# A change to a kernel

A Trainium2 kernel in raw Bass. Each change is traced through the code before it is run; then its result is given, and at the end why.

## The inputs

From the reference program:

~~~python
kernel_name = 'mk_hybrid_d1_jaxref_r8_1a0f43'
~~~

The reference program's inputs, by name, type and shape:

~~~text
L0_attn_a_x: float32 [2, 1024, 256]
L0_attn_a_Wq: float32 [256, 256]
L0_attn_a_Wk: float32 [256, 256]
L0_attn_a_Wv: float32 [256, 256]
L0_attn_a_Wo: float32 [256, 256]
L0_attn_b_attn_norm_w: float32 [256]
L0_attn_b_Wq: float32 [256, 256]
L0_attn_b_Wk: float32 [256, 256]
L0_attn_b_Wv: float32 [256, 256]
L0_attn_b_conv_q: float32 [256, 4]
L0_attn_b_conv_k: float32 [256, 4]
L0_attn_b_conv_v: float32 [256, 4]
L0_attn_b_Wbeta: float32 [32, 256]
L0_attn_b_out_norm_w: float32 [256]
L0_attn_b_Wout: float32 [256, 256]
L0_attn_b_mlp_norm_w: float32 [256]
L0_attn_b_Wgate: float32 [704, 256]
L0_attn_b_Wup: float32 [704, 256]
L0_attn_b_Wdown: float32 [256, 704]
L0_ffn_w_up_q: int32 [1024, 256]
L0_ffn_w_up_scale: float32 [1024, 4]
L0_ffn_b_up: float32 [1024]
L0_ffn_w_up_lora_a: float32 [256, 16]
L0_ffn_w_up_lora_b: float32 [16, 1024]
L0_ffn_w_down_q: int32 [256, 1024]
L0_ffn_w_down_scale: float32 [256, 16]
L0_ffn_b_down: float32 [256]
L0_ffn_w_down_lora_a: float32 [1024, 16]
L0_ffn_w_down_lora_b: float32 [16, 256]
~~~

## The kernel

This version passes the check below. Parts that the changes do not touch are left out, as marked.

~~~python
import concourse.bass as bass
from concourse import mybir
from contextlib import ExitStack
F32 = mybir.dt.float32
BF16 = mybir.dt.bfloat16
I32 = mybir.dt.int32
ACT = mybir.ActivationFunctionType
ALU = mybir.AluOpType
AX = mybir.AxisListType
B, T, D = 2, 1024, 256
H, DK = 32, 8
W = 128
NB = T // W
BT = B * W
KT = D // 128
HH = D // 128
HPH = H // HH
FF = 1024
FT = FF // 128
RANK = 16
QBLK = 64
INTER = 704
IT = (INTER + 127) // 128
TAPS = 4
C = 4
NC_ = W // C
VH = 2
VR = DK // VH
# ... lines 29 to 36 left out
LOG_EXP_SET = "natural_log_exp_and_others"
LN_EPS, RMS_EPS, L2_MIN2 = 1e-5, 1e-6, 1e-24
HALF = FT // 2
SUB = 32
# ... lines 41 to 46 left out
def layer_program(nc, a):
    with ExitStack() as ctx:
        def sb(name, shape, dt=F32):
            return ctx.enter_context(nc.sbuf_tensor(name, shape, dt))
        def sem(name):
            return ctx.enter_context(nc.semaphore(name))
        q_pieces = nc.dram_tensor("q_pieces", (NB, 3, HH, 128, B, W), BF16, kind="Internal").ap()
        k_pieces = nc.dram_tensor("k_pieces", (3, HH, 128, B, W + T), BF16, kind="Internal").ap()
# ... lines 55 to 58 left out
        ident = sb("ident", [128, 128])
        ones = sb("ones", [128, 128])
        head_sum = sb("head_sum", [128, 128])
        to_lanes = sb("to_lanes", [128, B * HH, 128])
        edge_mask_f = sb("edge_mask_f", [128, 2 * SUB])
        tri_mask_f = sb("tri_mask_f", [128, 2 * W])
        identb = sb("identb", [128, 128], BF16)
        edge_mask = sb("edge_mask", [128, 2 * SUB], BF16)
        tri_mask = sb("tri_mask", [128, 2 * W], BF16)
        stack_cols = sb("stack_cols", [128, 2])
        eps = sb("eps", [128, 6])
        wqkv_a = sb("wqkv_a", [128, KT, 3 * D])
        wo_a = sb("wo_a", [128, KT, D])
        wqkv_b = sb("wqkv_b", [128, KT, 3 * D])
        wbeta = sb("wbeta", [128, KT, B, 128])
        wout_b = sb("wout_b", [128, KT, D])
        wgu = sb("wgu", [128, KT, 2 * INTER])
        wdown_b = sb("wdown_b", [128, IT, D])
        norm_w = sb("norm_w", [128, 3, KT])
        conv_w = sb("conv_w", [128, 3, HH, TAPS])
        w_up = sb("w_up", [128, KT, FF])
        w_dn = sb("w_dn", [128, FT, D])
# ... lines 81 to 85 left out
        tok_c = sb("tok_c", [128, B, D])
        feat_c = sb("feat_c", [128, KT, B, W])
# ... lines 88 to 91 left out
        sq = sb("sq", [128, D])
# ... lines 93 to 100 left out
        x2 = sb("x2", [128, B, D])
        z = sb("z", [128, B, D])
        x2_c = sb("x2_c", [128, B, D])
        z_c = sb("z_c", [128, B, D])
        hid = sb("hid", [128, FT, BT])
        hid_c = sb("hid_c", [128, HALF, BT])
        sqk = sb("sqk", [128, 2, HH * BT])
        conv = sb("conv", [128, 3, HH * BT])
        pieces = conv[:].bitcast(BF16).rearrange("p s (a t) -> p (s a) t", a=2).rearrange("p (s j) t -> p s j t", s=2)
        rest = sqk
        x_next = x2
        tok_next = sqk[:, 0].rearrange("p (b d) -> p b d", b=B)
        q_stack = sb("q_stack", [128, 2, HPH, W], BF16)
        k_stack = sb("k_stack", [128, 2, HPH, 2 * W], BF16)
# ... lines 115 to 128 left out
        tm = sb("tm", [128, NC_, C, C])
        mm_ = sb("mm_", [128, C, C, NC_])
        tmp_t = sb("tmp_t", [128, NC_, C])
        k_til = sb("k_til", [128, NC_, C, DK])
        tmp_k = prodk.rearrange("p h b q c -> p (h b q c)")[:, 0:NC_ * C * DK].rearrange("p (c i k) -> p c i k", i=C, k=DK)
        lane_buf = sb("lane_buf", [128, NC_ * VR * C * (DK + 1)])
        first = lane_buf[:].rearrange("p (c v i k) -> p c v i k", v=VR, i=C, k=DK + 1)
        tmp_v = sb("tmp_v", [128, NC_, VR, C])
        u_l = sb("u_l", [128, NC_, VR, C])
        pair_l = u_l[:].rearrange("p c v i -> p (c v i)").rearrange("p (a c) -> p a c", c=NC_)
        state = sb("state", [128, NC_ + 1, VR, DK, C + 1])
        out_terms = lane_buf[:, 0:VR * W // 2 * (DK + C)].rearrange("p (v c i e) -> p v c i e", v=VR, i=C, e=DK + C)
        o_l = k_l[:].rearrange("p k t -> p (k t)")[:, 0:VR * W].rearrange("p (v c i) -> p v c i", v=VR, i=C)
        o_t = q_l[:, 0:DK // 2].rearrange("p k t -> p (k t)").rearrange("p (h b t) -> p h b t", h=HH, b=B)
        o_n = q_l[:, DK // 2:DK].rearrange("p k t -> p (k t)").rearrange("p (h b t) -> p h b t", h=HH, b=B)
        gate = probs[:, 0].rearrange("p (i t) -> p i t", i=2)
# ... lines 145 to 153 stand in the diff
        consts_cast = sem("consts_cast")
        weights_scaled = sem("weights_scaled")
        zeroed = sem("zeroed")
        pad_out = sem("pad_out")
        x_loaded = sem("x_loaded")
        x_used = sem("x_used")
        vstep = sem("vstep")
# ... lines 161 to 175 left out
        rest1 = sem("rest1")
        piece2 = sem("piece2")
        piece3 = sem("piece3")
        v_done = sem("v_done")
# ... lines 180 to 182 left out
        stack_init = sem("stack_init")
# ... lines 184 to 251 left out
        out_stored = sem("out_stored")
        inner = [(i, min(128, INTER - 128 * i)) for i in range(IT)]
        N_UNITS = B * H // 2
        STACK_DMAS = 2 * len(PIECE_PAIRS) + 1
# ... lines 256 to 262 stand in the diff
            (conv_w[:], a["conv_w"]),
            (wqkv_b[:], a["wqkv_b"].rearrange("(k p) n -> p k n", p=128)),
            (wbeta[:], a["wbeta"].rearrange("(k p) b n -> p k b n", p=128)),
            (norm_w[:], a["norm_w"]),
# ... lines 267 to 281 stand in the diff
        def terms_of(engine, cs, steps=range(C)):
            qc = q_l[:].rearrange("p k (c i) -> p i c k", i=C)
            n_c = cs.stop - cs.start
            for i in steps:
                for v in range(VR):
                    engine.tensor_tensor(out_terms[:, v, :, i, 0:DK], state[:, cs, v, :, C], qc[:, i, cs, :], ALU.mult)
                last = engine.tensor_tensor(
                    out_terms[:, :, :, i, DK:DK + C],
                    mm_[:, i, :, cs].rearrange("p j (o c) -> p o c j", o=1).broadcast_to([128, VR, n_c, C]),
                    u_l[:, cs].rearrange("p c v j -> p v c j"), ALU.mult)
# ... lines 292 to 323 stand in the diff
                sp.dma_start(x_next[:], x_v[bass.ds(n, 1)].rearrange("n p b d -> (n p) b d")).then_inc(x_loaded, 16)
            def load_residual(n):
                sp.wait_ge(x_used, n + 1)
                sp.dma_start(x_in[:], x_v[bass.ds(n, 1)].rearrange("n p b d -> (n p) b d")).then_inc(x_again, 16)
            def load_stacks(n, g):
                b, hh = divmod(g, HH)
                sp.dma_start(q_stack[MROW:MROW + 3, g % 2], a["zero_rows"]).then_inc(stacks_in[g % 2], 16)
                for r, (i, j) in enumerate(PIECE_PAIRS):
                    rows = slice(r * DK, (r + 1) * DK)
                    sp.dma_start(q_stack[rows, g % 2], q_pieces[bass.ds(n, 1), i, hh, :, b, :].rearrange(
                        "n (h d) t -> d (n h) t", d=DK)).then_inc(stacks_in[g % 2], 16)
                    sp.dma_start(k_stack[rows, g % 2], k_pieces[j, hh, :, b, bass.ds(n * W, 2 * W)].rearrange(
                        "(h d) t -> d h t", d=DK)).then_inc(stacks_in[g % 2], 16)
            def load_pad(n):
                for ring in range(2):
                    sp.dma_start(k_stack[PADROW:PADROW + 1, ring],
                                 a["pad_row"][:, n * W:(n + 2) * W].rearrange("a (o t) -> a o t", o=1)
                                 .broadcast_to([1, HPH, 2 * W])).then_inc(pad_in, 16)
            def pieces_to_dram(n):
                sp.wait_ge(piece3, n * 2 + 2)
                for p in range(3):
# ... lines 345 to 347 left out
                    for hh in range(HH):
                        sp.dma_start(k_pieces[p, hh, :, :, bass.ds(n * W + W, W)],
                                     pieces[:, 1, p, hh * BT:(hh + 1) * BT].rearrange("p (b t) -> p b t", b=B)
                                     ).then_inc(pieces_out, 16)
            def load_max(n, g):
                sp.wait_ge(m_copied, n * NG + g + 1)
                for j in range(3):
                    sp.dma_start(q_stack[MROW + j:MROW + j + 1, g % 2], m_rows[j * HPH:(j + 1) * HPH, g % 2, :]
# ... lines 356 to 364 left out
            def to_lanes_dma(n, after_c):
                sp.wait_ge(unit_ready, n * 2 + 2)
                sp.wait_ge(silu_ready, n * 3 + 3)
                for s, dst in enumerate((lane_q, lane_k, lane_v)):
                    for hh in range(HH):
                        sp.dma_start(dst[:, hh].rearrange("b p t -> p b t"),
# ... lines 371 to 375 left out
                for src, dst in ((lane_q, q_l), (lane_k, k_l)):
                    sp.dma_start(dst[:].rearrange("p k t -> p (k t)"),
                                 src.rearrange("b hh (h o d) t -> (b hh h) o (d t)", o=1, d=DK)
                                 .broadcast_to([B * H, VH, DK * W])).then_inc(lanes_in, 16)
                sp.dma_start(v_l[:].rearrange("p k t -> p (k t)"),
                             lane_v.rearrange("b hh (h v) t -> (b hh h) (v t)", v=VR)).then_inc(lanes_in, 16)
            def body(t, scan=True, following=True, front=True):
# ... lines 383 to 403 left out
                    load_residual(t + 2)
                if following:
                    to_lanes_dma(n, scan)
                if scan:
# ... lines 408 to 417 stand in the diff
            body(-1, scan=False)
            with sp.Fori(0, NB - 2) as t:
                body(t)
            body(NB - 2, front=False)
            body(NB - 1, following=False, front=False)
            sp.wait_ge(out_stored, 16 * NB + 16)
        @block.gpsimd
        def _(pool):
            pool.memset(q_stack[:], 0.0).then_inc(zeroed, 1)
            pool.memset(v_ext[:], 0.0).then_inc(gstep, 1)
            pool.wait_ge(gstep, 1)
            pool.memset(v_ext[:, :, :, :, DK:DK + 1], 1.0).then_inc(zeroed, 1)
            pool.memset(raw[:], 0.0).then_inc(zeroed, 1)
# ... lines 431 to 437 stand in the diff
                nonlocal steps
                steps += 1
                ins.then_inc(gstep, 1)
                pool.wait_ge(gstep, steps)
            def first_terms(n):
                pool.wait_ge(scanned, n + 1)
                terms_of(pool, slice(0, NC_ // 2)).then_inc(terms_ready, 1)
            def ffn_bias(n):
                pool.wait_ge(x1_ready, n + 1)
                pool.wait_ge(tok_ready, n * 3 + 2)
                for b in range(B):
                    last = pool.tensor_tensor(x1[:, b], x1[:, b], b_dn[:], ALU.add)
                last.then_inc(x1b_ready, 1)
            def residual(n):
                pool.wait_ge(y_ready, n + 1)
                pool.tensor_tensor(x2_c[:], x2_c[:], z_c[:], ALU.add).then_inc(xy_ready, 1)
            def ffn_bias_c(n):
                pool.wait_ge(tok_c_ready, n * 2 + 2)
                for b in range(B):
                    last = pool.tensor_tensor(z_c[:, b], z_c[:, b], b_dn[:], ALU.add)
                last.then_inc(x3b_ready, 1)
            def til(n):
# ... lines 460 to 462 left out
                for j in range(C):
                    for i in range(j, C):
                        dst = first[:, :, :, i, DK] if j == 0 else tmp_v[:, :, :, i]
                        last = pool.tensor_tensor(dst, tm[:, :, i, j:j + 1].broadcast_to([128, NC_, VR]),
                                                  vc[:, :, :, j], ALU.mult)
                    if j:
                        done(last)
                        last = pool.tensor_tensor(first[:, :, :, j:C, DK], first[:, :, :, j:C, DK],
                                                  tmp_v[:, :, :, j:C], ALU.add)
                    done(last)
                pool.nop().then_inc(til_ready, 1)
            def body(t, scan=True, following=True):
# ... lines 475 to 485 left out
                pool.sem_clear(gstep)
            body(-1, scan=False)
            with pool.Fori(0, NB - 2) as t:
                body(t)
            body(NB - 2)
# ... lines 491 to 500 stand in the diff
                steps += 1
                ins.then_inc(astep, 1)
                act.wait_ge(astep, steps)
            def rsqrt(dst, src, tmp, e, scale):
                done(act.activation(tmp, src, ACT.Ln, bias=eps[:, e:e + 1], scale=scale))
                return act.activation(dst, tmp, ACT.Exp, scale=-0.5)
# ... lines 507 to 521 left out
            def hold(n):
                act.wait_ge(z_ready, n + 1)
                act.wait_ge(out_stored, n * 16 + 16)
# ... lines 525 to 532 left out
            def piece_second(n):
                for s in range(2):
                    act.wait_ge(rest1, n * 2 + s + 1)
                    act.copy(pieces[:, s, 1], rest[:, s]).then_inc(piece2, 1)
            def values_out(n):
                act.wait_ge(qkv_done, n * 3 + 3)
                for b in range(B):
                    last = act.copy(v_ext[:, b, 1, :, 0:DK],
                                    bank[2][:, b * D:(b + 1) * D].rearrange("p (h d) -> p h d", d=DK))
                last.then_inc(v_done, 1)
# ... lines 543 to 581 left out
            def ffn(n, lo, hi):
                for i in range(lo, hi):
                    act.wait_ge(hid_done, n * FT + i + 1)
                    act.activation(hid[:, i, :], bank[1 + i % 2][:, 0:BT], ACT.Relu,
                                   bias=b_up[:, i:i + 1]).then_inc(hid_ready, 1)
            def norms_z(n):
# ... lines 588 to 591 left out
                rsqrt(rstd[:], lnv[:], lnt[:], 1, 1.0 / D).then_inc(sq_rstd, 1)
# ... lines 593 to 601 left out
            def silu_twice(n, s):
# ... lines 603 to 605 left out
                if s < 2:
                    act.wait_ge(silu_ready, n * 3 + s + 1)
                    act.activation(sqk[:, s], conv[:, s], ACT.Square).then_inc(sq_ready, 1)
            def l2_norms(n):
                for s in range(2):
# ... lines 611 to 613 left out
                    act.activation(sqk[:, s], sqk[:, s], ACT.Exp, scale=-0.5).then_inc(rn_ready, 1)
# ... lines 615 to 620 left out
            def output_rstd(n):
                act.wait_ge(oss_done, n + 1)
                rsqrt(rs_o[:], bank[6][:, 0:BT], rs_o[:], 1, 1.0 / D).then_inc(ors_ready, 1)
            def y_norm(n):
# ... lines 625 to 627 left out
                rsqrt(rstd_c[:], lnv_c[:], lnt_c[:], 1, 1.0 / D).then_inc(rstd_c_ready, 1)
            def gate_of(n, i):
                m = inner[i][1]
                act.wait_ge(gu_done, n * IT + i + 1)
                if i >= 2:
                    act.wait_ge(act_ready, n * IT + i - 1)
# ... lines 634 to 637 left out
            def ffn_c(n, lo, hi):
                for i in range(lo, hi):
                    act.wait_ge(hid_c_done, n * FT + i + 1)
# ... lines 641 to 644 left out
            def body(t, scan=True, following=True, front=True):
# ... lines 646 to 656 left out
                if following:
                    ffn(n, 2, FT)
# ... lines 659 to 682 left out
                if scan:
                    for i in range(2, IT):
                        gate_of(t, i)
                nc.scalar.preload_act_table_set(LOG_EXP_SET)
# ... lines 687 to 689 left out
                    norm_c(t)
                if following:
                    pairs_out(n)
                if scan:
# ... lines 694 to 708 stand in the diff
                body(t)
            body(NB - 2, front=False)
            body(NB - 1, following=False, front=False)
        AHEAD = 4
# ... lines 713 to 715 left out
        AHEAD = 4
        MAX_AT = [16 + k // PER for k in range(2 * UPG)] + [69 + k // PER for k in range(2 * UPG)]
        PIECES_AT = [(0, 18), (1, 20), (2, 71), (3, 73)]
        OUT_AT, NEXT_AT = (50, 68), (90, 98)
# ... lines 720 to 757 stand in the diff
                steps += 1
                ins.then_inc(vstep, 1)
                return steps
            def done(ins):
                dve.wait_ge(vstep, mark(ins))
            def flat(x):
                return x[:].rearrange("p b d -> p (b d)")
            def variance(src, st, m_v, ready):
                for b in range(B):
                    last = dve.bn_stats(st[:, b], src[:, b])
                done(last)
# ... lines 769 to 771 left out
            def subtract_scale(src, dst, m_v, rs, rs_sem, rs_count):
                dve.wait_ge(rs_sem, rs_count)
                for b in range(B):
                    last = dve.tensor_scalar(dst[:, b], src[:, b], m_v[:, b, 0:1], rs[:, b:b + 1],
                                             ALU.subtract, ALU.mult)
                return last
            def normalise(src, dst, st, m_v, rs, ready, rs_sem, rs_count):
                variance(src, st, m_v, ready)
                return subtract_scale(src, dst, m_v, rs, rs_sem, rs_count)
# ... lines 781 to 785 left out
            def rests_first(n):
                for s in range(2):
                    dve.wait_ge(piece1, n * 2 + s + 1)
                    dve.tensor_tensor(rest[:, s], bank[6 + s][:], pieces[:, s, 0], ALU.subtract).then_inc(rest1, 1)
# ... lines 790 to 799 left out
            def max_piece(n, g, step, before):
                nm = nmx[:, g]
                if step == 0:
                    dve.wait_ge(max_done, n * N_UNITS + (g + 1) * UPG)
                    return mark(dve.tensor_scalar(nm, mx[:, g], -1.0, None, ALU.mult))
                dve.wait_ge(vstep, before)
# ... lines 806 to 813 left out
            def out_scale(n, g):
# ... lines 815 to 818 left out
                dve.tensor_tensor(
                    tok[:, b, hh * 128:(hh + 1) * 128].rearrange("p (h d) -> p h d", d=DK), ov[:, :, 0:DK],
                    rden[:].rearrange("p (h o) -> p h o", o=1).broadcast_to([128, HPH, DK]),
                    ALU.mult).then_inc(o_scaled, 1)
            def first_residual(n):
# ... lines 824 to 826 left out
                dve.nop().then_inc(x1_ready, 1)
                normalise(x1, tok, stats, mv, rstd, vars_ready, rstd_ready, n * 2 + 1).then_inc(tok_ready, 1)
            def second_residual(n, after_c):
# ... lines 830 to 834 left out
                dve.nop().then_inc(x_used, 1)
# ... lines 836 to 843 left out
            def convolve(n, s, front):
# ... lines 845 to 847 left out
                for tap in range(TAPS):
                    for hh in range(HH):
                        src = raw[:, s, hh, :, tap:tap + W]
                        dst = conv[:, s, hh * BT:(hh + 1) * BT].rearrange("p (b t) -> p b t", b=B)
# ... lines 852 to 867 left out
            def units(n):
                for s in range(2):
                    dve.wait_ge(rn_ready, n * 2 + s + 1)
                    dve.tensor_tensor(conv[:, s], conv[:, s], sqk[:, s], ALU.mult).then_inc(unit_ready, 1)
# ... lines 872 to 897 left out
            def inverse_rows(n):
# ... lines 899 to 908 left out
                dve.nop().then_inc(tm_ready, 1)
# ... lines 910 to 939 left out
            def scan(n, lo, hi, following, front):
# ... lines 941 to 944 left out
                for c in range(lo, hi):
# ... lines 946 to 951 left out
                    dve.wait_ge(vstep, at)
# ... lines 953 to 955 left out
                    dve.wait_ge(vstep, at)
# ... lines 957 to 962 left out
                    dve.wait_ge(vstep, at)
# ... lines 964 to 966 left out
                    dve.wait_ge(vstep, at)
                    if (c + 1) * (DK + 1) >= NC_ // 2 * (DK + C) > c * (DK + 1):
                        dve.nop().then_inc(scanned, 1)
# ... lines 970 to 986 left out
            def y_of(n):
                dve.wait_ge(wout_done, n + 1)
                dve.wait_ge(held, n + 1)
                dve.tensor_tensor(flat(z_c), bank[6][:], flat(z_c), ALU.add).then_inc(y_ready, 1)
# ... lines 991 to 996 left out
            def act_of(n, i):
                m = inner[i][1]
                dve.wait_ge(gate_ready, n * IT + i + 1)
                if i == HALF:
                    dve.wait_ge(mlp_half, n + 1)
                dve.tensor_tensor(hid_c[0:m, i % HALF], bank[6 + i % 2][0:m, BT:2 * BT], gate[0:m, i % 2],
                                  ALU.mult).then_inc(act_ready, 1)
# ... lines 1004 to 1018 left out
            def body(t, has_scan=True, following=True, front=True):
# ... lines 1020 to 1032 left out
                if following:
                    out_scale(n, 3)
                    dve.wait_ge(o_scaled, n * 4 + 4)
                    dve.nop().then_inc(tok_ready, 1)
# ... lines 1037 to 1074 left out
                if has_scan:
                    for i in range(HALF, IT):
# ... lines 1077 to 1086 left out
                    inverse_head(n)
                    inverse_rows(n)
                    til_keys(n)
                    scan(n, 0, AHEAD, False, False)
# ... lines 1091 to 1100 stand in the diff
                body(t)
            body(NB - 2, front=False)
# ... lines 1103 to 1121 stand in the diff
                for k in range(KT):
                    for b in range(B):
                        at = (k * B + b) * W
                        last = pe.transpose(dst_bank[:, at:at + W], src[:, b, k * 128:(k + 1) * 128], ident[:])
# ... lines 1126 to 1136 left out
            def to_tokens(dst, src, w, tiles):
                for b in range(B):
                    for k, m in tiles:
                        last = pe.matmul(dst[:, b * D:(b + 1) * D], src[0:m, k, b * W:(b + 1) * W],
                                         w[0:m, k, :], start=(k == 0), stop=(k == tiles[-1][0]))
                return last
            def to_tokens_c(w, tiles, final):
                for b in range(B):
                    for k, m in tiles:
                        last = pe.matmul(bank[4 + b][:, 0:D], hid_c[0:m, k % HALF, b * W:(b + 1) * W],
                                         w[0:m, k, :], start=(k == 0), stop=(k == final))
                return last
            def queries_keys(n, s):
                if s == 0:
                    pe.wait_ge(feat_next, n + 1)
                for hh in range(HH):
                    for k in range(KT):
                        last = pe.matmul(bank[6 + s][:, hh * BT:(hh + 1) * BT],
                                         wqkv_a[:, k, s * D + hh * 128:s * D + (hh + 1) * 128],
                                         fc[:, k], start=(k == 0), stop=(k == KT - 1))
                last.then_inc(qkv_done, 1)
            def values_in(n, b):
                for k in range(KT):
                    last = pe.matmul(bank[2][:, b * D:(b + 1) * D], feat_c[:, k, b, :],
                                     wqkv_a[:, k, 2 * D:3 * D], start=(k == 0), stop=(k == KT - 1))
                if b == B - 1:
                    last.then_inc(qkv_done, 1)
            def scores_max(n, g, lo, hi):
                if lo == 0:
                    pe.wait_ge(stacks_in[g % 2], (n * (NG // 2) + g // 2 + 1) * 16 * STACK_DMAS)
                for v in range(lo, hi):
# ... lines 1168 to 1172 left out
                    for e in range(2):
                        pe.matmul(edges[:, :, e * W:e * W + SUB], identb[:],
                                  edge_mask[:, e * SUB:(e + 1) * SUB].rearrange("p (o s) -> p o s", o=1)
                                  .broadcast_to([128, 2, SUB]), start=(e == 0), stop=False, skip_group_check=True)
                    for hp in range(2):
                        for s in range(W // SUB):
                            last = pe.matmul(pb[s * SUB:(s + 1) * SUB, hp * SPAN:(hp + 1) * SPAN],
                                             q_stack[:, g % 2, 2 * v + hp, s * SUB:(s + 1) * SUB],
# ... lines 1181 to 1183 left out
            def turn_max(n, g):
# ... lines 1185 to 1189 left out
                pe.transpose(bank_b[0:5 * HPH, 0:W], mpieces[:, g].rearrange("p j h -> p (j h)"),
                             identb[:]).then_inc(m_turned, 1)
# ... lines 1192 to 1230 left out
            def attention(n, after_c, front):
                for pair in range(NG // 2):
# ... lines 1233 to 1239 left out
                    if pair == 0:
                        pe.wait_ge(v_done, n + 1)
                        if after_c:
                            pe.wait_ge(out_stored, n * 16)
# ... lines 1244 to 1265 left out
                to_tokens(bank[1], f, wo_a, [(k, 128) for k in range(KT)]).then_inc(wo_done, 1)
                if front:
                    values_in(n + 1, 1)
            def ffn_up(n, lo, hi, front):
                if lo == 0:
                    turn_a(n, 2)
                    pe.wait_ge(x1_ready, n + 1)
                    if front:
                        pe.wait_ge(v_done, n + 2)
                for i in range(lo, hi):
                    if i >= 2:
                        pe.wait_ge(hid_ready, n * FT + i - 1)
# ... lines 1278 to 1281 left out
            def ffn_down(n):
                pe.wait_ge(hid_ready, n * FT + FT)
                to_tokens(bank[3], hid, w_dn, [(k, 128) for k in range(FT)]).then_inc(ffn_done, 1)
# ... lines 1285 to 1298 left out
            def square_sums(n):
                for s in range(2):
                    pe.wait_ge(raw_ready, n * 3 + s + 1)
                    pe.wait_ge(sq_ready, n * 2 + s + 1)
                    pe.matmul(bank[1 + s][:], head_sum[:], sqk[:, s], start=True, stop=True).then_inc(ss_done, 1)
# ... lines 1304 to 1312 left out
            def output_sums(n, front):
                pe.wait_ge(osq_ready, n + 1)
                if front:
                    pe.wait_ge(rest1, n * 2 + 6)
# ... lines 1317 to 1320 left out
            def output_product(n):
                pe.wait_ge(on_ready, n + 1)
                pe.wait_ge(ors_ready, n + 1)
                to_tokens(bank[6], o_n.rearrange("p k b t -> p k (b t)"), wout_b,
                          [(k, 128) for k in range(KT)]).then_inc(wout_done, 1)
            def gate_up(n, i):
# ... lines 1327 to 1330 left out
                if i >= 2:
                    pe.wait_ge(act_ready, n * IT + i - 1)
                for g in range(2):
                    for k in range(KT):
                        last = pe.matmul(bank[6 + i % 2][0:m, g * BT:(g + 1) * BT],
                                         wgu[:, k, g * INTER + 128 * i:g * INTER + 128 * i + m],
                                         fc[:, k], start=(k == 0), stop=(k == KT - 1))
                last.then_inc(gu_done, 1)
            def mlp_down(n, half, following):
                if half == 0:
                    if following:
                        pe.wait_ge(beta_exp, n + 2)
                    pe.wait_ge(act_ready, n * IT + HALF)
                    to_tokens_c(wdown_b, inner[:HALF], IT - 1).then_inc(mlp_half, 1)
                else:
                    pe.wait_ge(act_ready, n * IT + IT)
                    to_tokens_c(wdown_b, inner[HALF:], IT - 1).then_inc(mlp_done, 1)
            def ffn_c_up(n, lo, hi):
                for i in range(lo, hi):
                    if i == 0:
                        pe.wait_ge(feat_c_ready, n * 2 + 2)
                    if i >= 2:
                        pe.wait_ge(hid_c_ready, n * FT + i - 1)
                    for k in range(KT):
                        last = pe.matmul(bank[6 + i % 2][:, 0:BT], w_up[:, k, i * 128:(i + 1) * 128],
                                         fc[:, k], start=(k == 0), stop=(k == KT - 1))
                    last.then_inc(hid_c_done, 1)
            def ffn_c_down(n, half):
                pe.wait_ge(hid_c_ready, n * FT + (half + 1) * HALF)
                to_tokens_c(w_dn, [(k, 128) for k in range(half * HALF, (half + 1) * HALF)], FT - 1
                            ).then_inc((ffn_c_half, ffn_c_done)[half], 1)
            def body(t, scan=True, following=True, front=True):
                n = t + 1
                if following:
                    attention(n, scan, front)
                    ffn_up(n, 0, HALF, front)
                    ffn_up(n, HALF, FT, front)
# ... lines 1368 to 1375 left out
                if scan:
                    turn_c(t, 1)
                    for i in range(IT):
# ... lines 1379 to 1385 left out
                    pairs(n)
                if scan:
                    turn_c(t, 2)
                    ffn_c_up(t, 0, HALF + 2)
# ... lines 1390 to 1400 stand in the diff
            body(NB - 2, front=False)
            body(NB - 1, following=False, front=False)
def kernel(**inputs):
    import numpy as np
# ... lines 1405 to 1410 left out
    rows = lambda v: v.reshape(-1, 128).T
    ar = {
        "x": g[A + "x"],
        "wqkv_a": np.concatenate([g[A + "Wq"].T, g[A + "Wk"].T, g[A + "Wv"].T], axis=1),
        "wo_a": g[A + "Wo"].T,
        "wqkv_b": np.concatenate([g[Bp + "Wq"].T, g[Bp + "Wk"].T, g[Bp + "Wv"].T], axis=1),
        "wout_b": g[Bp + "Wout"].T,
        "wgu": np.concatenate([g[Bp + "Wgate"].T, g[Bp + "Wup"].T], axis=1),
        "wdown_b": g[Bp + "Wdown"].T,
        "norm_w": np.stack([rows(g[Bp + n]) for n in ("attn_norm_w", "out_norm_w", "mlp_norm_w")], axis=1),
        "conv_w": np.stack([g[Bp + n].reshape(HH, 128, TAPS).transpose(1, 0, 2)
                            for n in ("conv_q", "conv_k", "conv_v")], axis=1),
        "q_up": g[Fp + "w_up_q"].T, "s_up": g[Fp + "w_up_scale"].T, "b_up": rows(g[Fp + "b_up"]),
        "lora_a_up": g[Fp + "w_up_lora_a"].T, "lora_b_up": g[Fp + "w_up_lora_b"],
        "q_dn": g[Fp + "w_down_q"].T, "s_dn": g[Fp + "w_down_scale"].T, "b_dn": g[Fp + "b_down"][None],
        "lora_a_dn": g[Fp + "w_down_lora_a"].T, "lora_b_dn": g[Fp + "w_down_lora_b"],
    }
    wb = np.zeros((D, B, B, H, VH), np.float32)
    for b in range(B):
        wb[:, b, b] = g[Bp + "Wbeta"].T[:, :, None]
    ar["wbeta"] = wb.reshape(D, B, B * H * VH)
    p = np.arange(128)
    ar["ident"] = np.eye(128, dtype=np.float32)
    ar["ones"] = np.ones((128, 128), np.float32)
    ar["head_sum"] = (p[:, None] // DK == p[None] // DK).astype(np.float32)
# ... lines 1436 to 1440 left out
    ar["edge_mask"] = np.concatenate([np.where(c32 < q32, -BIG, 0), np.where(c32 > q32, -BIG, 0)], 1).astype(np.float32)
    ar["tri_mask"] = np.concatenate([np.where(p[:, None] < p[None], -BIG, 0),
# ... lines 1443 to 1446 left out
    ar["stack_cols"] = cols
    ar["eps"] = np.tile(np.array([[LN_EPS, RMS_EPS, -L2_MIN2, L2_MIN2, 1, -1]], np.float32), (128, 1))
# ... lines 1449 to 1454 left out
    for name, v in ar.items():
        v = np.ascontiguousarray(v)
        arrays[f"in_{name}"] = v
        aps[name] = nc.dram_tensor(f"in_{name}", v.shape, mybir.dt.from_np(v.dtype), kind="ExternalInput").ap()
    aps["out"] = nc.dram_tensor("out_x", (B, T, D), F32, kind="ExternalOutput").ap()
# ... lines 1460 to 1462 left out
~~~

## The check

Each version is built for the chip and then run in the instruction-level simulator with its race detector on. The run must end, and the outputs must be finite and agree with the reference within bounds. A version can fail by a data race, a semaphore race, a deadlock, NaN or inf, wrong values, a read of memory that it has not written, or a refusal by the build. The simulator fills memory that was never written with NaN and refuses most reads of bytes that still belong to an earlier tile. The race detector takes semaphore waits and drains, with what follows from them, as order. Queue order serves between TensorE's matmuls and transposes, except in the row-tile case below; on another engine it does not order a compute instruction's write after an earlier compute instruction's read, whatever the distance. It also counts as data races, when nothing orders them, two engines on one PSUM bank and 32-partition quadrant, reads included; two matmuls from different row tiles of one tiling mode into one bank and quadrant; and two Pool instructions in which different Q7 cores both read or both write the same 16 partitions, the cores being counted from each operand's start partition. A wait on an engine's compute instruction covers its earlier compute instructions. Most reads of SBUF or PSUM bytes last written under another tensor's name are refused, padding included.

## Change 1, to the kernel above

~~~diff
--- before.py
+++ after.py
@@ -145,9 +145,11 @@
         bank = [ctx.enter_context(nc.psum_tensor(f"bank{i}", [128, 512], F32)) for i in range(8)]
         score_bank = (bank[3], bank[4], bank[6])
         bank_b = bank[0][:, :].bitcast(BF16)
+        early_in = sem("early_in")
         consts_in = sem("consts_in")
         weights_in = sem("weights_in")
         quant_in = sem("quant_in")
+        dequantised = sem("dequantised")
         lora_in = sem("lora_in")
         lora_prod = sem("lora_prod")
         lora_added = sem("lora_added")
@@ -256,7 +258,6 @@
         x_v = a["x"].rearrange("b (n p) d -> n p b d", p=W)
         out_v = a["out"].rearrange("b (n p) d -> n p b d", p=W)
         plain = [
-            (wqkv_a[:], a["wqkv_a"].rearrange("(k p) n -> p k n", p=128)),
             (wo_a[:], a["wo_a"].rearrange("(k p) n -> p k n", p=128)),
             (b_up[:], a["b_up"]),
             (b_dn[:], a["b_dn"].broadcast_to([128, D])),
@@ -267,15 +268,18 @@
             (wout_b[:], a["wout_b"].rearrange("(k p) n -> p k n", p=128)),
             (wgu[:], a["wgu"].rearrange("(k p) n -> p k n", p=128)),
         ]
-        consts = [(ident[:], a["ident"]), (ones[:], a["ones"]), (head_sum[:], a["head_sum"]),
+        early = [(ident[:], a["ident"]), (eps[:], a["eps"])]
+        consts = [(ones[:], a["ones"]), (head_sum[:], a["head_sum"]),
                   (to_lanes[:], a["to_lanes"]), (edge_mask_f[:], a["edge_mask"]),
-                  (tri_mask_f[:], a["tri_mask"]), (stack_cols[:], a["stack_cols"]), (eps[:], a["eps"])]
-        q_up = k_stack[:, 0].rearrange("p a b -> p (a b)").bitcast(I32)
-        q_dn = k_stack[:, 1].rearrange("p a b -> p (a b)").bitcast(I32)
+                  (tri_mask_f[:], a["tri_mask"]), (stack_cols[:], a["stack_cols"])]
+        staged = state[:].rearrange("p c v k j -> p (c v k j)").bitcast(I32)
+        q_up = staged[:, 0:KT * FF]
+        q_dn = staged[:, KT * FF:KT * FF + FT * D]
         s_up = lane_buf[:, 0:KT * FF]
         s_dn = lane_buf[:, KT * FF:KT * FF + FT * D]
-        lora_a_up = sqk[0:RANK, 0, 0:D]
-        lora_b_dn = sqk[0:RANK, 0, D:2 * D]
+        small = u_l[:].rearrange("p c v i -> p (c v i)")
+        lora_a_up = small[0:RANK, 0:D]
+        lora_b_dn = small[0:RANK, D:2 * D]
         lora_b_up = hid[0:RANK, 0:4, :].rearrange("p a b -> p (a b)")
         lora_a_dn = hid[0:RANK, 4:8, :].rearrange("p a b -> p (a b)")
         block = ctx.enter_context(nc.Block())
@@ -292,32 +296,6 @@
             return last
         @block.sync
         def _(sp):
-            for dst, src in consts:
-                sp.dma_start(dst, src).then_inc(consts_in, 16)
-            sp.dma_start(q_up.rearrange("p (k n) -> p k n", k=KT),
-                         a["q_up"].rearrange("(k p) n -> p k n", p=128)).then_inc(quant_in, 16)
-            sp.dma_start(q_dn.rearrange("p (k n) -> p k n", k=FT),
-                         a["q_dn"].rearrange("(k p) n -> p k n", p=128)).then_inc(quant_in, 16)
-            for half in range(128 // QBLK):
-                rows = slice(half * QBLK, (half + 1) * QBLK)
-                for k in range(KT):
-                    sp.dma_start(s_up[rows, k * FF:(k + 1) * FF],
-                                 a["s_up"][2 * k + half:2 * k + half + 1, :].broadcast_to([QBLK, FF])
-                                 ).then_inc(quant_in, 16)
-                for k in range(FT):
-                    sp.dma_start(s_dn[rows, k * D:(k + 1) * D],
-                                 a["s_dn"][2 * k + half:2 * k + half + 1, :].broadcast_to([QBLK, D])
-                                 ).then_inc(quant_in, 16)
-            for dst, src in [(lora_a_up, a["lora_a_up"]), (lora_b_dn, a["lora_b_dn"]),
-                             (lora_b_up, a["lora_b_up"]), (lora_a_dn, a["lora_a_dn"])]:
-                sp.dma_start(dst, src).then_inc(lora_in, 16)
-            sp.wait_ge(zeroed, 1)
-            for p in range(3):
-                for hh in range(HH):
-                    sp.dma_start(k_pieces[p, hh, :, :, 0:W],
-                                 q_stack[:, 0, 0:B, :]).then_inc(pad_out, 16)
-            sp.wait_ge(pad_out, 16 * 3 * HH)
-            sp.wait_ge(stack_init, 2)
             def load_x(n, after_c):
                 if after_c:
                     sp.wait_ge(held, n - 1)
@@ -408,10 +386,21 @@
                     sp.wait_ge(out_ready, t + 1)
                     sp.dma_start(out_v[bass.ds(t, 1)].rearrange("n p b d -> (n p) b d"), z_c[:]
                                  ).then_inc(out_stored, 16)
+            for dst, src in early:
+                sp.dma_start(dst, src).then_inc(early_in, 16)
             load_x(0, False)
+            for dst, src in consts:
+                sp.dma_start(dst, src).then_inc(consts_in, 16)
+            sp.wait_ge(zeroed, 1)
+            for p in range(3):
+                for hh in range(HH):
+                    sp.dma_start(k_pieces[p, hh, :, :, 0:W],
+                                 q_stack[:, 0, 0:B, :]).then_inc(pad_out, 16)
             load_residual(0)
             pieces_to_dram(0)
             sp.wait_ge(pieces_out, 144)
+            sp.wait_ge(pad_out, 16 * 3 * HH)
+            sp.wait_ge(stack_init, 2)
             for g in range(2):
                 load_stacks(0, g)
             load_pad(0)
@@ -431,7 +420,11 @@
             pool.memset(mpieces[:], 0.0).then_inc(zeroed, 1)
             pool.memset(tm[:], 0.0).then_inc(zeroed, 1)
             pool.memset(mm_[:], 0.0).then_inc(zeroed, 1)
-            pool.memset(state[:], 0.0).then_inc(zeroed, 1)
+            pool.memset(state[:, NC_], 0.0).then_inc(zeroed, 1)
+            for dst, src in plain:
+                pool.dma_start(dst, src).then_inc(weights_in, 16)
+            for i, m in inner:
+                pool.dma_start(wdown_b[0:m, i, :], a["wdown_b"][128 * i:128 * i + m, :]).then_inc(weights_in, 16)
             pool.sem_clear(gstep)
             steps = 0
             def done(ins):
@@ -491,10 +484,21 @@
             body(NB - 1, following=False)
         @block.scalar
         def _(act):
-            for dst, src in plain:
-                act.dma_start(dst, src).then_inc(weights_in, 16)
-            for i, m in inner:
-                act.dma_start(wdown_b[0:m, i, :], a["wdown_b"][128 * i:128 * i + m, :]).then_inc(weights_in, 16)
+            nc.scalar.preload_act_table_set(LOG_EXP_SET)
+            act.dma_start(wqkv_a[:], a["wqkv_a"].rearrange("(k p) n -> p k n", p=128)).then_inc(early_in, 16)
+            act.dma_start(q_up.rearrange("p (k n) -> p k n", k=KT),
+                          a["q_up"].rearrange("(k p) n -> p k n", p=128)).then_inc(quant_in, 16)
+            act.dma_start(q_dn.rearrange("p (k n) -> p k n", k=FT),
+                          a["q_dn"].rearrange("(k p) n -> p k n", p=128)).then_inc(quant_in, 16)
+            for half in range(128 // QBLK):
+                rows = slice(half * QBLK, (half + 1) * QBLK)
+                for scales, name, tiles in ((s_up, "s_up", KT), (s_dn, "s_dn", FT)):
+                    src = a[name].rearrange("(k h) n -> h k n", h=128 // QBLK)[half:half + 1]
+                    act.dma_start(scales[rows].rearrange("p (k n) -> p k n", k=tiles),
+                                  src.broadcast_to([QBLK, tiles, src.shape[2]])).then_inc(quant_in, 16)
+            for dst, src in [(lora_a_up, a["lora_a_up"]), (lora_b_dn, a["lora_b_dn"]),
+                             (lora_b_up, a["lora_b_up"]), (lora_a_dn, a["lora_a_dn"])]:
+                act.dma_start(dst, src).then_inc(lora_in, 16)
             steps = 0
             def done(ins):
                 nonlocal steps
@@ -694,15 +698,15 @@
                     turn_c(t, 2)
                     ffn_c(t, 0, FT)
                 act.sem_clear(astep)
-            act.wait_ge(consts_in, 16 * len(consts))
-            act.wait_ge(weights_in, 16 * (len(plain) + IT))
-            nc.scalar.preload_act_table_set(LOG_EXP_SET)
+            act.wait_ge(early_in, 16 * (len(early) + 1))
             norm_next(0)
             turn_next(0)
             piece_first(0, 0, False)
             piece_first(0, 1, False)
+            act.wait_ge(zeroed, 7)
             values_out(0)
             piece_second(0)
+            act.wait_ge(weights_in, 16 * (len(plain) + IT))
             act.sem_clear(astep)
             body(-1, scan=False)
             with act.Fori(0, NB - 2) as t:
@@ -720,38 +724,6 @@
         CUTS = (26, 30, NC_)
         @block.vector
         def _(dve):
-            dve.wait_ge(consts_in, 16 * len(consts))
-            dve.tensor_copy(identb[:], ident[:])
-            dve.tensor_copy(edge_mask[:], edge_mask_f[:])
-            dve.tensor_copy(tri_mask[:], tri_mask_f[:]).then_inc(consts_cast, 1)
-            dve.wait_ge(quant_in, 16 * (2 + 2 * (KT + FT)))
-            dve.scalar_tensor_tensor(out=w_up[:].rearrange("p k n -> p (k n)"), in0=q_up, scalar=-7.5,
-                                     in1=s_up, op0=ALU.add, op1=ALU.mult)
-            dve.scalar_tensor_tensor(out=w_dn[:].rearrange("p k n -> p (k n)"), in0=q_dn, scalar=-7.5,
-                                     in1=s_dn, op0=ALU.add, op1=ALU.mult).then_inc(vstep, 1)
-            dve.wait_ge(vstep, 1)
-            dve.wait_ge(lora_prod, 1)
-            for k in range(KT):
-                for c in range(2):
-                    w = w_up[:, k, c * 512:(c + 1) * 512]
-                    dve.tensor_tensor(w, w, bank[2 * k + c][:], ALU.add)
-            for k in range(FT // 2):
-                w = w_dn[:, 2 * k:2 * k + 2, :].rearrange("p a n -> p (a n)")
-                dve.tensor_tensor(w, w, bank[4 + k][:], ALU.add).then_inc(lora_added, 1)
-            dve.wait_ge(weights_in, 16 * (len(plain) + IT))
-            for k in range(KT):
-                for w, i in ((wqkv_b[:, k], 0), (wbeta[:, k], 0), (wout_b[:, k], 1), (wgu[:, k], 2)):
-                    last = dve.tensor_scalar(w, w, norm_w[:, i, k:k + 1], None, ALU.mult)
-            last.then_inc(weights_scaled, 1)
-            dve.wait_ge(zeroed, 7)
-            dve.wait_ge(pad_out, 16 * 3 * HH)
-            dve.tensor_scalar(q_stack[:], q_stack[:], stack_cols[:, 0:1], None, ALU.add).then_inc(stack_init, 1)
-            dve.memset(k_stack[:], 0.0).then_inc(vstep, 1)
-            dve.wait_ge(vstep, 2)
-            dve.tensor_scalar(k_stack[:], k_stack[:], stack_cols[:, 1:2], None, ALU.add).then_inc(stack_init, 1)
-            dve.sem_clear(vstep)
-            dve.nop().then_inc(x_used, 1)
-            dve.nop().then_inc(out_stored, 16)
             steps = 0
             def mark(ins):
                 nonlocal steps
@@ -1091,10 +1063,42 @@
                 if has_scan:
                     result(t)
                 dve.sem_clear(vstep)
+            dve.nop().then_inc(x_used, 1)
+            dve.nop().then_inc(out_stored, 16)
+            dve.wait_ge(early_in, 16 * (len(early) + 1))
             norm_next_vars(0)
             norm_next_apply(0)
+            dve.wait_ge(zeroed, 7)
+            dve.wait_ge(consts_in, 16 * len(consts))
+            dve.wait_ge(pad_out, 16 * 3 * HH)
+            dve.tensor_scalar(q_stack[:], q_stack[:], stack_cols[:, 0:1], None, ALU.add).then_inc(stack_init, 1)
+            done(dve.memset(k_stack[:], 0.0))
+            dve.tensor_scalar(k_stack[:], k_stack[:], stack_cols[:, 1:2], None, ALU.add).then_inc(stack_init, 1)
             rests_first(0)
             rests_second(0)
+            dve.wait_ge(consts_in, 16 * len(consts))
+            dve.tensor_copy(identb[:], ident[:])
+            dve.tensor_copy(edge_mask[:], edge_mask_f[:])
+            dve.tensor_copy(tri_mask[:], tri_mask_f[:]).then_inc(consts_cast, 1)
+            dve.wait_ge(quant_in, 16 * (2 + 2 * (KT + FT)))
+            dve.scalar_tensor_tensor(out=w_up[:].rearrange("p k n -> p (k n)"), in0=q_up, scalar=-7.5,
+                                     in1=s_up, op0=ALU.add, op1=ALU.mult)
+            dve.scalar_tensor_tensor(out=w_dn[:].rearrange("p k n -> p (k n)"), in0=q_dn, scalar=-7.5,
+                                     in1=s_dn, op0=ALU.add, op1=ALU.mult).then_inc(dequantised, 1)
+            dve.wait_ge(dequantised, 1)
+            dve.wait_ge(lora_prod, 1)
+            for k in range(KT):
+                for c in range(2):
+                    w = w_up[:, k, c * 512:(c + 1) * 512]
+                    dve.tensor_tensor(w, w, bank[2 * k + c][:], ALU.add)
+            for k in range(FT // 2):
+                w = w_dn[:, 2 * k:2 * k + 2, :].rearrange("p a n -> p (a n)")
+                dve.tensor_tensor(w, w, bank[4 + k][:], ALU.add).then_inc(lora_added, 1)
+            dve.wait_ge(weights_in, 16 * (len(plain) + IT))
+            for k in range(KT):
+                for w, i in ((wqkv_b[:, k], 0), (wbeta[:, k], 0), (wout_b[:, k], 1), (wgu[:, k], 2)):
+                    last = dve.tensor_scalar(w, w, norm_w[:, i, k:k + 1], None, ALU.mult)
+            last.then_inc(weights_scaled, 1)
             dve.sem_clear(vstep)
             body(-1, has_scan=False)
             with dve.Fori(0, NB - 2) as t:
@@ -1103,19 +1107,6 @@
             body(NB - 1, following=False, front=False)
         @block.tensor
         def _(pe):
-            pe.wait_ge(lora_in, 64)
-            for k in range(KT):
-                for c in range(2):
-                    pe.matmul(bank[2 * k + c][:], lora_a_up[:, k * 128:(k + 1) * 128],
-                              lora_b_up[:, c * 512:(c + 1) * 512], start=True, stop=True)
-            for k in range(FT):
-                last = pe.matmul(bank[4 + k // 2][:, (k % 2) * D:(k % 2 + 1) * D],
-                                 lora_a_dn[:, k * 128:(k + 1) * 128], lora_b_dn, start=True, stop=True)
-            last.then_inc(lora_prod, 1)
-            pe.wait_ge(lora_added, FT // 2)
-            pe.wait_ge(weights_scaled, 1)
-            pe.wait_ge(consts_cast, 1)
-            pe.wait_ge(stack_init, 2)
             f = feat[:].rearrange("p k b t -> p k (b t)")
             fc = feat_c[:].rearrange("p k b t -> p k (b t)")
             def turn(src, dst_bank):
@@ -1390,11 +1381,27 @@
                     ffn_c_down(t, 0)
                     ffn_c_up(t, HALF + 2, FT)
                     ffn_c_down(t, 1)
+            pe.wait_ge(early_in, 16 * (len(early) + 1))
             turn_next(0)
             queries_keys(0, 0)
             queries_keys(0, 1)
             values_in(0, 0)
             values_in(0, 1)
+            pe.wait_ge(rest1, 2)
+            pe.wait_ge(v_done, 1)
+            pe.wait_ge(lora_in, 64)
+            for k in range(KT):
+                for c in range(2):
+                    pe.matmul(bank[2 * k + c][:], lora_a_up[:, k * 128:(k + 1) * 128],
+                              lora_b_up[:, c * 512:(c + 1) * 512], start=True, stop=True)
+            for k in range(FT):
+                last = pe.matmul(bank[4 + k // 2][:, (k % 2) * D:(k % 2 + 1) * D],
+                                 lora_a_dn[:, k * 128:(k + 1) * 128], lora_b_dn, start=True, stop=True)
+            last.then_inc(lora_prod, 1)
+            pe.wait_ge(lora_added, FT // 2)
+            pe.wait_ge(weights_scaled, 1)
+            pe.wait_ge(consts_cast, 1)
+            pe.wait_ge(stack_init, 2)
             body(-1, scan=False)
             with pe.Fori(0, NB - 2) as t:
                 body(t)
~~~

### Trace

1. The hunks, in the diff's order.
   - Two new semaphores: `early_in`, `dequantised`.
   - `wqkv_a` leaves `plain`.
   - `ident` and `eps` move from `consts` to `early`. `q_up`/`q_dn` move from `k_stack` to `state` (int32 view). `lora_a_up`/`lora_b_dn` move from `sqk` to `u_l`.
   - SP's opening block is removed: constants, quantised weights, scales, LoRA, pad rows, the waits on `pad_out` and `stack_init`. Parts of it return after the SP function definitions.
   - Pool: the `state` memset narrows to `state[:, NC_]`; Pool now issues the `plain` and `wdown_b` DMAs.
   - Activation: issues `wqkv_a`, `q_up`, `q_dn`, the scales (reshaped DMAs) and LoRA. Its waits become `early_in`, `zeroed` 7, later `weights_in`.
   - Vector: the dequantise, LoRA add, scaling and stack block moves behind the first norm.
   - Tensor: the LoRA products move behind `values_in(0, 1)`, with waits on `rest1` and `v_done`.

2. `early_in`. SP issues two DMAs (`ident`, `eps`), each +16, and Activation issues `wqkv_a`, +16: 48 in all. Waits on Activation, Vector and Tensor are `16 * (len(early) + 1)` = 16*3 = 48. Only the full total meets them, so no partial count can pass. `eps` is needed by `rsqrt` and `ident` by the first transposes, and `wqkv_a` by `queries_keys`. All are covered.

3. Staging in `state`. `state` is [128, 33, 4, 8, 5], since NC_ = 128/4 = 32 and VR = 8/2 = 4. That is 33*160 = 5280 words per partition. `q_up` takes words 0 to 2047 and `q_dn` 2048 to 4095. Pool's memset covers `state[:, 32]`, words 5120 to 5279. Does the memset collide with the DMAs? No: 4095 is below 5120. The former full memset would have collided, and it is gone. The int32 view keeps the tensor's name.

4. `small` is `u_l`: 32*4*4 = 512 words. `lora_a_up` is words 0 to 255 and `lora_b_dn` 256 to 511, which is exactly `2 * D` = 512. The products now run after the first norm, and `tok_next` and `rest` both live in `sqk`. Could that overwrite the LoRA operands? No longer, because they are in `u_l`. The operands left in `hid` are first touched by `ffn` inside `body`.

5. PSUM. The LoRA products write banks 0 to 7. Banks 6 and 7 are read by `rests_first`, which increments `rest1` twice, and Tensor waits `rest1` 2. Bank 2 is read by `values_out`, which increments `v_done`, and Tensor waits 1. `piece1` precedes `rest1`, so Activation's reads ordered by it are covered as well. The bank used by `turn_next` is left out of the print; `queries_keys(0, 0)` waits `feat_next` 1, whose producer lines are also left out. Nothing printed shows a conflict.

6. `zeroed`. Pool's increments: `q_stack`, the second `v_ext` memset, `raw`, `mpieces`, `tm`, `mm_`, `state[:, NC_]`: seven. Activation waits 7 before `values_out` writes `v_ext`; Vector waits 7 before it touches `q_stack`; SP's wait of 1 follows the first memset. These counts agree.

7. SP's new order. `load_residual(0)` waits `x_used` 1, supplied by Vector's `dve.nop().then_inc(x_used, 1)` ahead of its first wait. `pieces_to_dram(0)` waits `piece3` 2, which depends on the first norm and the piece split, with Vector first passing `pad_out` 96. SP issues the six pad DMAs before `load_residual(0)`, so 6*16 = 96 is reached. `stack_init` 2 comes from Vector before `rests_first`. Is there a cycle between SP and Vector here? No: each wait is met by work that stands earlier on the other queue.

8. `weights_in`. Pool issues every entry of `plain` and IT = 6 pieces of `wdown_b`, each +16. The waits are `16 * (len(plain) + IT)`, and `plain` shrank with the list, so the total matches.

9. `quant_in`. Is the new number of DMAs the number waited for? Activation issues `q_up` (+16) and `q_dn` (+16). Then `for half in range(128 // QBLK)` gives two trips, 128/64 = 2, and the inner loop runs over `(s_up, "s_up", KT)` and `(s_dn, "s_dn", FT)`, one DMA each:
   - half 0: s_up → 48, s_dn → 64.
   - half 1: s_up → 80, s_dn → 96.

   The final value is 96.

   Vector's wait is `dve.wait_ge(quant_in, 16 * (2 + 2 * (KT + FT)))`. KT = 2 and FT = 8, so it is 16*(2 + 20) = 352. The removed SP code issued one DMA per `k`: per half KT + FT = 10, in all 2 + 20 = 22 DMAs, 352. The count was right for that code; each new DMA covers all `k` through `"(k h) n -> h k n"`, and the wait kept the old formula.

10. Could the increment be larger per DMA, or come from elsewhere? Each line has `.then_inc(quant_in, 16)`. The Trainium skill's DMA page says a completed DMA contributes its full increment, 16, however many engines carry it. So splitting over more engines adds nothing. The old total was exactly the removed SP block's, so no other incrementer was needed, and the diff adds none. The value stops at 96, short by 256.

11. Consequences. Vector stops at that wait and never increments `dequantised` or `lora_added` and never runs `weights_scaled`. Tensor issues the LoRA products, sets `lora_prod`, then waits `lora_added` 4 for ever. Activation enters `body(-1)` and SP its own prologue work, but both depend on Tensor and Vector. No engine can free Vector.

12. Does anything fail before this? The scale DMA's shapes agree: the source is [1, KT, FF] broadcast to [64, KT, FF], the destination `s_up[rows]` viewed as [64, KT, FF]; s_dn likewise with 8 and 256. The new `dequantised` wait of 1 follows its own increment and closes the read after write into the LoRA add. The printed prologue shows no earlier fault.

13. Forecast: the `quant_in` wait of 352 against a reachable 96 is certain on every schedule. No race or refusal is visible before it, so the run should stop with Vector and Tensor waiting.

Verdict before the run: it deadlocks (chance of passing: 2 in 100).

### Result

The version deadlocked.

~~~text
DeadlockException: Deadlock detected!
simulate(): machine quiescent with 19 timeline(s) still parked — deadlock:
  core 0 I-113: parked on SemWait { wait: SyncWait { sync_type: semaphore, id: 144, ant_name: Some("m_copied"), wait_mode: sem_ge_imm, wait_value: Some(1), wait_reg: None }, receive_overhead_ns: 0 }
  core 0 I-1749: parked on SemWait { wait: SyncWait { sync_type: semaphore, id: 103, ant_name: Some("quant_in"), wait_mode: sem_ge_imm, wait_value: Some(352), wait_reg: None }, receive_overhead_ns: 7 }
  core 0 I-3836: parked on SemWait { wait: SyncWait { sync_type: semaphore, id: 107, ant_name: Some("lora_added"), wait_mode: sem_ge_imm, wait_value: Some(4), wait_reg: None }, receive_overhead_ns: 12 }
  core 0 I-599: parked on SemWait { wait: SyncWait { sync_type: semaphore, id: 154, ant_name: Some("x1_ready"), wait_mode: sem_ge_imm, wait_value: Some(1), wait_reg: None }, receive_overhead_ns: 8 }
  core 0 I-820: parked on SemWait { wait: SyncWait { sync_type: semaphore, id: 143, ant_name: Some("m_turned"), wait_mode: sem_ge_imm, wait_value: Some(1), wait_reg: None }, receive_overhead_ns: 8 }
[cut]
~~~

## Trying a fix

Step 9 found this fault: instruction I-1749 is parked on `quant_in` at 352, while six DMAs give 96. I-3836, parked on `lora_added` at 4, follows from it. The wait must count two weights plus two scale DMAs per half; the merged DMAs can stay.

~~~diff
--- before.py
+++ after.py
@@ -1081,5 +1081,5 @@
             dve.tensor_copy(edge_mask[:], edge_mask_f[:])
             dve.tensor_copy(tri_mask[:], tri_mask_f[:]).then_inc(consts_cast, 1)
-            dve.wait_ge(quant_in, 16 * (2 + 2 * (KT + FT)))
+            dve.wait_ge(quant_in, 16 * (2 + 2 * (128 // QBLK)))
             dve.scalar_tensor_tensor(out=w_up[:].rearrange("p k n -> p (k n)"), in0=q_up, scalar=-7.5,
                                      in1=s_up, op0=ALU.add, op1=ALU.mult)
~~~

The wait becomes 16 * (2 + 2 * 2) = 96, the full sum of the six DMAs, so it passes only once all staged weights and scales have landed. Vector then reaches `lora_added` and `weights_scaled`, which frees Tensor. The first fault may have hidden another: `state` now keeps staged words outside `state[:, NC_]`, and left-out scan lines must write before they read. The printed waits on PSUM and staging look sufficient, so a pass is likely. Chance of passing: 87 in 100.

The patched version passed the check.

The run confirms the new total of 96 and, in the simulator, the rest of the reordered prologue, including the staging in `state` that the forecast doubted; the patched version was not run on a chip. The patch cures the fault: Vector still waits for all six transfers, so it gives up no order, overlap or part of the change. Going back to one scale DMA per `k` would also meet the old wait, but drops the merged DMAs.

## Why change 1 failed

The rule comes from the code: a semaphore can reach only the sum of the increments that its lines make.

A chip would be harmed too. The Trainium skill's DMA page gives the full count as 16 per completed DMA here, so the wait is unsatisfiable, and its hang guide lists such waits as a cause of hangs (not run on a chip).

The trace in hindsight. Step 9 decided it, and step 10 ruled out extra increments.

Step 11 is likely wrong in "SP its own prologue work". The message parks an `m_copied` wait for 1, which in the printed code is in `load_max`; the printed prologue calls no `load_max`, so SP had likely finished the prologue and entered `body(-1, scan=False)`.

Step 5 rested partly on left-out lines for `turn_next` and for Activation's reads behind `piece1`. The first result shows that Tensor reached the `lora_added` wait, as step 11 said. The patched version retains the early-norm order, the `state` and `u_l` staging, and the moved LoRA products, so its pass closes those doubts for the simulator.

To carry over. When per-tile DMAs are merged into one strided DMA, recount every increment on their semaphore, loop trip by loop trip, and compare the sum with each wait, including a wait that the diff merely moves to another place.
